# A change to a kernel

A Trainium2 kernel in Tile. Each change is traced through the code before it is run; then its result is given, and at the end why.

## The inputs

The reference program's inputs, by name, type and shape:

~~~text
L0_attn_x: float32 [8, 1024, 256]
L0_attn_w_qkv: float32 [768, 256]
L0_attn_w_proj: float32 [256, 256]
L0_attn_b_proj: float32 [256]
L0_ffn_gate_w: float32 [16, 256]
L0_ffn_gate_b: float32 [16]
L0_ffn_We1: float32 [16, 256, 128]
L0_ffn_be1: float32 [16, 128]
L0_ffn_We2: float32 [16, 128, 256]
L0_ffn_be2: float32 [16, 256]
L0_ffn_We3: float32 [16, 256, 128]
L0_ffn_be3: float32 [16, 128]
L0_ffn_ws1: float32 [256, 256]
L0_ffn_bs1: float32 [256]
L0_ffn_ws2: float32 [256, 256]
L0_ffn_bs2: float32 [256]
L0_ffn_ws3: float32 [256, 256]
L0_ffn_bs3: float32 [256]
~~~

## The kernel

This version passes the check below. Parts that the changes do not touch are left out, as marked.

~~~python
from contextlib import ExitStack
from functools import partial
import concourse.bass as bass
import concourse.tile as tile
from concourse import mybir
from concourse.ap import dram_disjoint_views
from concourse.masks import make_identity
from concourse._compat import with_exitstack
F32 = mybir.dt.float32
I32 = mybir.dt.int32
BF16 = mybir.dt.bfloat16
U32 = mybir.dt.uint32
AF = mybir.ActivationFunctionType
ALU = mybir.AluOpType
AX = mybir.AxisListType
PSUM = bass.MemoryType.PSUM
P = 128
BIG = 3.0e38
LN_EPS = 1e-5
ATTN_EPS = 1.1920928955078125e-07
@with_exitstack
def macaron_kernel(
# ... lines 23 to 39 left out
):
    nc = tc.nc
    B, N, D = x.shape
    E = wexp.shape[1]
    WROW = wexp.shape[2]
    HD = 16
    H = D // HD
    NT = N // P
    NC = D // P
    NS = ws1.shape[1] // P
    TB = 512
    TPB = TB // P
    NB = N // TB
    NG = 4
    EPG = E // NG
    T = B * N
    K = 2
    RB = 256
    NR = RB // P
    CAP = T + P
    DR = D + 8
    SKIP = 1 << 24
    HT = TPB
    VL = 8
    N1 = ((T - N) * K - E * (RB - 1)) // RB // VL * VL
    N2 = -(-((K * T - E) // P + E - NR * N1) // VL) * VL
    NBLK = N1 + N2 // NR
    NBH = -(-max(N1, N2 + 1) // VL) * VL
    MB = T // P
    USUAL = (K * T) // RB + E // NR // 2 + 1
    GC = P // HT
    const = ctx.enter_context(tc.tile_pool(name="const", bufs=1))
    wp = ctx.enter_context(tc.tile_pool(name="weights", bufs=1))
    xpool = ctx.enter_context(tc.tile_pool(name="xres", bufs=4))
    big = ctx.enter_context(tc.tile_pool(name="big", bufs=3))
    mid = ctx.enter_context(tc.tile_pool(name="mid", bufs=3))
    rp = ctx.enter_context(tc.tile_pool(name="route", bufs=1))
    ps_h = ctx.enter_context(tc.tile_pool(name="ps_h", bufs=2, space=PSUM))
    ps_y = ctx.enter_context(tc.tile_pool(name="ps_y", bufs=2, space=PSUM))
    ps_m = ctx.enter_context(tc.tile_pool(name="ps_m", bufs=2, space=PSUM))
    x_v = x.rearrange("b (p j) d -> b p j d", p=P)
    out_v = out.rearrange("b (p j) d -> b p j d", p=P)
    xs_d = tc.dram_tile([E * CAP + RB, DR], F32, name="xs_d")
    xs_views = dram_disjoint_views(xs_d, B * NT * K + E + 2)
    ys_d = tc.dram_tile([K * T, D], F32, name="ys_d")
# ... lines 85 to 88 left out
    def load_x(b, src, pieces=1):
        xt = xpool.tile([P, NT, D], F32, tag="x", name=f"x_{b}")
        n = NT // pieces
        for i in range(pieces):
            nc.sync.dma_start(
                out=xt[:, i * n : (i + 1) * n, :], in_=src[:, i * n : (i + 1) * n, :]
            )
        return xt
    xs = {0: load_x(0, x_v[0], 4)}
    ws1_sb = wp.tile([P, NC, NS * P], F32, name="ws1_sb")
    ws3_sb = wp.tile([P, NC, NS * P], F32, name="ws3_sb")
    ws2_sb = wp.tile([P, NS, D], F32, name="ws2_sb")
    nc.sync.dma_start(out=ws1_sb[:], in_=ws1.rearrange("(c p) i -> p c i", p=P))
    nc.sync.dma_start(out=ws3_sb[:], in_=ws3.rearrange("(c p) i -> p c i", p=P))
    gwT = wp.tile([P, NC, GC], F32, name="gwT")
    nc.vector.memset(gwT[:], 0.0)
    nc.sync.dma_start(out=gwT[:, :, 0:E], in_=gate_wT.rearrange("(c p) e -> p c e", p=P))
    bc = const.tile([P, 2 * NS], F32, name="bc")
# ... lines 107 to 109 left out
    gb = const.tile([P, E], F32, name="gb")
    nc.sync.dma_start(out=gb[:], in_=gate_b.partition_broadcast(P))
    hb2 = const.tile([P, D], F32, name="hb2")
    nc.sync.dma_start(out=hb2[:], in_=bs2.partition_broadcast(P))
    nc.vector.tensor_scalar(hb2[:], hb2[:], 0.5, None, ALU.mult)
    bpj = const.tile([P, D], F32, name="bpj")
    nc.sync.dma_start(out=bpj[:], in_=b_proj.partition_broadcast(P))
    wall = wp.tile([P, E, WROW], F32, name="wall")
    wqk_sb = wp.tile([P, NC, 2 * D], F32, name="wqk_sb")
    wv_sb = wp.tile([P, NC, D], F32, name="wv_sb")
    wproj_sb = wp.tile([P, NC, D], F32, name="wproj_sb")
    HALF = TPB * D
    E_KEPT = E - -(-8 * HALF // WROW)
    def lent(i, name):
        o = E_KEPT * WROW + i * HALF
        return wall.rearrange("p e w -> p (e w)")[:, o : o + HALF]
    def load_experts(lo):
        for g in range(4):
            es = slice(lo + g * (E - lo) // 4, lo + (g + 1) * (E - lo) // 4)
            nc.sync.dma_start(out=wall[:, es, :], in_=wexp[:, es, :])
    def load_late_weights():
        load_experts(0)
        nc.sync.dma_start(out=wqk_sb[:], in_=w_qkT.rearrange("(c p) f -> p c f", p=P))
        nc.sync.dma_start(out=wv_sb[:], in_=w_v.rearrange("(c p) f -> p c f", p=P))
        nc.sync.dma_start(out=wproj_sb[:], in_=w_projT.rearrange("(c p) f -> p c f", p=P))
    ident = const.tile([P, P], F32, name="ident")
    make_identity(nc, ident[:])
    eps_ln = const.tile([P, 1], F32, name="eps_ln")
    nc.gpsimd.memset(eps_ln[:], LN_EPS)
    early = rp.tile([P, 1], F32, tag="rstd", name="early", bufs=2)
    nc.scalar.activation(early[:], eps_ln[:], AF.Sqrt)
    def ramp(n, first, step, name):
        t = const.tile([P, n], F32, name=name)
        nc.gpsimd.iota(
            t[:], pattern=[[step, n]], base=first, channel_multiplier=0,
            allow_small_or_imprecise_dtypes=True,
        )
        return t
    rev = ramp(E, E, -1, "rev")
    eoff = ramp(E, 0, CAP, "eoff")
    iblk = ramp(NBH, 0, 1, "iblk")
    gm1 = ramp(NG, -1, 1, "gm1")
    before = const.tile([P, NG, NG], F32, name="before")
    nc.gpsimd.memset(before[:], 1.0)
    nc.gpsimd.affine_select(
        out=before[:], in_=before[:], pattern=[[-1, NG], [1, NG]],
        compare_op=ALU.is_gt, fill=0.0, base=0, channel_multiplier=0,
    )
    headmask = const.tile([P, P // HD, HD], F32, name="headmask")
    nc.gpsimd.memset(headmask[:], 1.0)
    nc.gpsimd.affine_select(
        out=headmask[:], in_=headmask[:], pattern=[[-HD, P // HD], [0, HD]],
        compare_op=ALU.is_ge, fill=0.0, base=0, channel_multiplier=1,
    )
    nc.gpsimd.affine_select(
        out=headmask[:], in_=headmask[:], pattern=[[HD, P // HD], [0, HD]],
        compare_op=ALU.is_ge, fill=0.0, base=HD - 1, channel_multiplier=-1,
    )
    mask2d = headmask.rearrange("p h d -> p (h d)")
    ones = const.tile([P, P], F32, name="ones")
    nc.gpsimd.memset(ones[:], 1.0)
    ones_c = const.tile([P, P], BF16, name="ones_c")
    nc.gpsimd.memset(ones_c[:], 1.0)
    nlow = const.tile([P, P], BF16, name="nlow")
    nc.gpsimd.memset(nlow[:], -1.0)
    nc.gpsimd.affine_select(
        out=nlow[:], in_=nlow[:], pattern=[[-1, P]], compare_op=ALU.is_ge, fill=0.0,
        base=0, channel_multiplier=1,
    )
    scanm = const.tile([P, E, NT], BF16, name="scanm")
    nc.gpsimd.memset(scanm[:], 1.0)
    nc.gpsimd.memset(scanm[:, :, 0:1], 0.0)
    NXT, NXT_KEPT = 6, 2
    shared_room = {}
    def room(name):
        if "pool" in shared_room:
            shared_room.pop("ctx").close()
        shared_room["ctx"] = ExitStack()
        shared_room["pool"] = shared_room["ctx"].enter_context(
            tc.tile_pool(name=name, bufs=1, reuse_waits="tile")
        )
        shared_room["turn"] = 0
    def half(tag, shape, name, dtype=F32):
        if tag == "xnT":
            n = shared_room["turn"] % NXT
            shared_room["turn"] += 1
            if n < NXT - NXT_KEPT:
                return shared_room["pool"].tile(
                    shape, dtype, tag=tag, name=name, bufs=NXT - NXT_KEPT
                )
            return big.tile(shape, dtype, tag=tag, name=name, bufs=NXT_KEPT)
        return big.tile(shape, dtype, tag=tag, name=name, bufs={"xn": 8, "k": 2}[tag])
    def biases(which):
        room(f"biases{which}")
        b2 = shared_room["pool"].tile([P, E, D], F32, tag="b2", name=f"b2_{which}", bufs=1)
        for g in range(4):
            es = slice(g * E // 4, (g + 1) * E // 4)
            nc.sync.dma_start(out=b2[:, es, :], in_=be2[es, :].partition_broadcast(P))
        shared_room["turn"] = NXT - NXT_KEPT
        return b2
# ... lines 210 to 212 left out
    def layernorm(xt, name, res, width, parts=1):
        n = NT // parts
        for part in range(parts):
            mv = rp.tile([P, n, 2], F32, tag="mv", name=f"mv_{name}_{part}", bufs=2)
            for t in range(n):
                st = rp.tile([P, 6], F32, tag="st", name=f"st_{name}_{part}_{t}", bufs=4)
# ... lines 219 to 222 left out
            rstd = rp.tile([P, n], F32, tag="rstd", name=f"rstd_{name}_{part}", bufs=2)
            nc.scalar.activation(rstd[:], mv[:, :, 1], AF.Sqrt, bias=eps_ln[:])
            nc.vector.reciprocal(rstd[:], rstd[:])
            nmr = rp.tile([P, n], F32, tag="nmr", name=f"nmr_{name}_{part}", bufs=2)
            nc.vector.scalar_tensor_tensor(
                nmr[:], mv[:, :, 0], -1.0, rstd[:], ALU.mult, ALU.mult
            )
            for i in range(n):
                h, t = divmod(part * n + i, HT)
                if t == 0:
                    res.append(half("xn", [P, HT, width], f"xn_{name}_{h}"))
                    if width == D + 1:
                        nc.gpsimd.memset(res[h][:, :, D : D + 1], 1.0)
                nc.scalar.activation(
                    res[h][:, t, 0:D], xt[:, part * n + i, :], AF.Identity,
# ... lines 238 to 241 left out
    def transposed(xns, name, res, places=None):
        for nb, xn in enumerate(xns):
            xnT = places[nb] if places else half("xnT", [P, NC, TB], f"xnT_{name}_{nb}")
            for c in range(NC):
                pt = ps_m.tile([P, TPB, P], F32, tag="m", name=f"pt_{name}_{nb}_{c}")
                for t in range(TPB):
                    nc.tensor.transpose(
                        pt[:, t, :], xn[:, t, c * P : (c + 1) * P], ident[:]
                    )
                nc.scalar.copy(xnT[:, c, :], pt.rearrange("p t n -> p (t n)"))
            res.append(xnT)
            yield
    def tile_of(halves, c, j):
        return halves[j // HT][:, c, (j % HT) * P : (j % HT + 1) * P]
    def pick_first_max(vals, n, name, oh):
        mx = rp.tile([P, NT], F32, tag="mx", name=f"mx_{name}")
        nc.vector.tensor_reduce(mx[:], vals, axis=AX.X, op=ALU.max)
        nc.vector.tensor_tensor(
            oh, vals, mx[:].unsqueeze(2).to_broadcast([P, NT, n]), ALU.is_equal
        )
        nc.vector.tensor_tensor(
            oh, oh, rev[:, E - n : E].unsqueeze(1).to_broadcast([P, NT, n]), ALU.mult
        )
        nc.vector.tensor_reduce(mx[:], oh, axis=AX.X, op=ALU.max)
        nc.vector.tensor_tensor(
            oh, oh, mx[:].unsqueeze(2).to_broadcast([P, NT, n]), ALU.is_equal
        )
    def layernorm_both(xt, name, res):
        for h in range(NB):
            res.append(half("xn", [P, HT, DR], f"xn_{name}_{h}"))
        tiles = [(xt[:, j, :], res[j // HT][:, j % HT, 0:D]) for j in range(NT)]
        mv = rp.tile([P, HT, 2], F32, tag="mv", name=f"mv_{name}", bufs=2)
        sums = rp.tile([P, HT, 2], F32, tag="mv", name=f"sums_{name}", bufs=2)
        rstd = rp.tile([P, NT], F32, tag="rstd", name=f"rstd_{name}", bufs=2)
        nmr = rp.tile([P, NT], F32, tag="nmr", name=f"nmr_{name}", bufs=2)
        one, two = slice(0, HT), slice(HT, NT)
        for t in range(HT):
            st = rp.tile([P, 6], F32, tag="st", name=f"st_{name}_{t}", bufs=4)
            nc.vector.bn_stats(out=st[:], in_=tiles[t][0])
            nc.vector.bn_aggr(out=mv[:, t, :], in_=st[:])
            x_, xn = tiles[HT + t]
            nc.scalar.activation(xn, x_, AF.Identity, accum_out=sums[:, t, 0:1])
            if t % 2:
                yield
        nc.vector.tensor_scalar(nmr[:, two], sums[:, :, 0], -1.0 / D, None, ALU.mult)
        for t in range(HT):
            x_, xn = tiles[HT + t]
            nc.scalar.activation(
                xn, x_, AF.Square, bias=nmr[:, HT + t : HT + t + 1],
                accum_out=sums[:, t, 1:2],
            )
            if t % 2:
                yield
        nc.scalar.activation(rstd[:, one], mv[:, :, 1], AF.Sqrt, bias=eps_ln[:])
        nc.scalar.activation(
            rstd[:, two], sums[:, :, 1], AF.Sqrt, bias=eps_ln[:], scale=1.0 / D
        )
        nc.vector.reciprocal(rstd[:], rstd[:])
        nc.vector.scalar_tensor_tensor(
            nmr[:, one], mv[:, :, 0], -1.0, rstd[:, one], ALU.mult, ALU.mult
        )
        nc.vector.tensor_tensor(nmr[:, two], nmr[:, two], rstd[:, two], ALU.mult)
        for j, (x_, xn) in enumerate(tiles):
            nc.scalar.activation(
                xn, x_, AF.Identity, bias=nmr[:, j : j + 1], scale=rstd[:, j : j + 1]
            )
            if j % HT == HT - 1:
                yield
    def new_base(which):
        base = rp.tile([P, E], F32, tag="base", name=f"base_{which}", bufs=2)
        nc.gpsimd.tensor_copy(base[:], eoff[:])
        return base
    def route(base, which, b, xns, xnT, fine=False):
        name = f"{which}_{b}"
        pgT = ps_m.tile([P, NB, P], F32, tag="m", name=f"pgT_{name}")
        for nb in range(NB):
            for c in range(NC):
                for t in range(HT):
                    g = slice(t * GC, (t + 1) * GC)
                    nc.tensor.matmul(
                        pgT[g, nb, :], gwT[:, c, :], xnT[nb][:, c, t * P : (t + 1) * P],
                        start=(c == 0), stop=(c == NC - 1), tile_position=(0, t * GC),
                    )
        gT = mid.tile([P, NB, P], F32, tag="hb", name=f"gT_{name}", bufs=3)
        nc.scalar.copy(gT[:], pgT[:])
        yield
        pgs = ps_m.tile([P, NT, GC], F32, tag="m", name=f"pg_{name}")
        for nb in range(NB):
            nc.tensor.transpose(
                pgs[:, nb * HT : (nb + 1) * HT, :].rearrange("p t e -> p (t e)"),
                gT[:, nb, :], ident[:],
            )
        pg = pgs[:, :, 0:E]
        sm = rp.tile([P, NT], F32, tag="sm", name=f"sm_{name}")
        pr = rp.tile([P, NT, E], F32, tag="pr", name=f"pr_{name}")
        nc.vector.tensor_reduce(sm[:], pg, axis=AX.X, op=ALU.max)
        nc.vector.tensor_tensor(
            pr[:], pg, sm[:].unsqueeze(2).to_broadcast([P, NT, E]), ALU.subtract
        )
        nc.scalar.activation(pr[:], pr[:], AF.Exp)
        nc.vector.tensor_reduce(sm[:], pr[:], axis=AX.X, op=ALU.add)
        nc.vector.reciprocal(sm[:], sm[:])
        nc.vector.tensor_tensor(
            pr[:], pr[:], sm[:].unsqueeze(2).to_broadcast([P, NT, E]), ALU.mult
        )
        yield
        sc = rp.tile([P, NT, E], F32, tag="sc", name=f"sc_{name}")
        nc.vector.tensor_tensor(
            sc[:], pr[:], gb[:].unsqueeze(1).to_broadcast([P, NT, E]), ALU.add
        )
        pairs = sc.rearrange("p j (q two) -> p (j q) two", two=2)
        npair = NT * E // 2
        hi = rp.tile([P, npair], F32, tag="hi", name=f"hi_{name}")
        lo = rp.tile([P, npair], F32, tag="lo", name=f"lo_{name}")
        nc.vector.tensor_tensor(hi[:], pairs[:, :, 0], pairs[:, :, 1], ALU.max)
        nc.vector.tensor_tensor(lo[:], pairs[:, :, 0], pairs[:, :, 1], ALU.min)
        hv = hi.rearrange("p (g two) -> p g two", two=2)
        lv = lo.rearrange("p (g two) -> p g two", two=2)
        gs = rp.tile([P, NT, NG], F32, tag="gs", name=f"gs_{name}")
        g2 = rp.tile([P, NT * NG], F32, tag="g2", name=f"g2_{name}")
        l2 = rp.tile([P, NT * NG], F32, tag="l2", name=f"l2_{name}")
        gsv = gs.rearrange("p j g -> p (j g)")
        nc.vector.tensor_tensor(l2[:], lv[:, :, 0], lv[:, :, 1], ALU.max)
        nc.vector.tensor_tensor(g2[:], hv[:, :, 0], hv[:, :, 1], ALU.min)
        nc.vector.tensor_tensor(g2[:], g2[:], l2[:], ALU.max)
        nc.vector.tensor_tensor(gsv, hv[:, :, 0], hv[:, :, 1], ALU.max)
        nc.vector.tensor_tensor(gsv, gsv, g2[:], ALU.add)
        yield
        cg = rp.tile([P, NT, NG, NG], F32, tag="cum", name=f"cg_{name}")
        nc.vector.tensor_tensor(
            cg[:], gs[:].unsqueeze(3).to_broadcast([P, NT, NG, NG]),
            gs[:].unsqueeze(2).to_broadcast([P, NT, NG, NG]), ALU.is_ge,
        )
        nc.vector.tensor_tensor(
            cg[:], cg[:], before[:].unsqueeze(1).to_broadcast([P, NT, NG, NG]), ALU.mult
        )
        won = rp.tile([P, NT, NG], F32, tag="won", name=f"won_{name}")
        lost = rp.tile([P, NT, NG], F32, tag="lost", name=f"lost_{name}")
        nc.vector.tensor_reduce(lost[:], cg.rearrange("p j a g -> p j g a"), axis=AX.X, op=ALU.add)
        nc.vector.tensor_reduce(won[:], cg[:], axis=AX.X, op=ALU.add)
        nc.vector.tensor_tensor(lost[:], lost[:], won[:], ALU.subtract)
        nc.vector.tensor_tensor(
            lost[:], lost[:], gm1[:].unsqueeze(1).to_broadcast([P, NT, NG]), ALU.is_ge
        )
        scv = sc.rearrange("p j (g e) -> p (j g) e", e=EPG)
        nc.vector.scalar_tensor_tensor(
            scv,
            lost.rearrange("p j g -> p (j g)").unsqueeze(2).to_broadcast([P, NT * NG, EPG]),
            -BIG, scv, ALU.mult, ALU.add,
        )
        yield
        oh = rp.tile([P, NT, K, E], F32, tag="oh", name=f"oh_{name}")
        rest = rp.tile([P, NT, E], F32, tag="sel", name=f"rest_{name}")
        pick_first_max(sc[:], E, f"{name}a", oh[:, :, 0, :])
        nc.vector.scalar_tensor_tensor(rest[:], oh[:, :, 0, :], -BIG, sc[:], ALU.mult, ALU.add)
        yield
        pick_first_max(rest[:], E, f"{name}b", oh[:, :, 1, :])
        sel = rp.tile([P, E, NT], BF16, tag="sel", name=f"sel_{name}")
        cum = rp.tile([P, E, NT], BF16, tag="cum", name=f"cum_{name}")
# ... lines 401 to 403 left out
        nc.vector.tensor_tensor_scan(
            cum.rearrange("p e j -> p (e j)"), scanm.rearrange("p e j -> p (e j)"),
            sel.rearrange("p e j -> p (e j)"), 0.0, ALU.mult, ALU.add,
        )
        if fine:
            yield
        pr_ = ps_m.tile([P, E * NT + E], F32, tag="m", name=f"prk_{name}")
        nc.tensor.matmul(
            pr_[:, 0 : E * NT], nlow[:], sel.rearrange("p e j -> p (e j)"),
            start=True, stop=False,
        )
        nc.tensor.matmul(
            pr_[:, 0 : E * NT], ones_c[:], cum.rearrange("p e j -> p (e j)"),
            start=False, stop=True,
        )
        nc.tensor.matmul(
            pr_[:, E * NT : E * NT + E], ones_c[:], cum[:, :, NT - 1], start=True, stop=True
        )
        yield
        tmp2 = rp.tile([P, NT, K, E], F32, tag="tmp", name=f"tmpw_{name}")
        nc.vector.tensor_tensor(
            tmp2[:], oh[:], pr[:].unsqueeze(2).to_broadcast([P, NT, K, E]), ALU.mult
        )
        cw = rp.tile([P, NT, K], F32, tag="cw", name=f"cw_{name}", bufs=2)
        nc.vector.tensor_reduce(cw[:], tmp2[:], axis=AX.X, op=ALU.add)
        rk = rp.tile([P, E, NT], F32, tag="sc", name=f"rk_{name}")
        nc.vector.tensor_tensor(
            rk[:], pr_[:, 0 : E * NT].rearrange("p (e j) -> p e j", j=NT),
            base[:].unsqueeze(2).to_broadcast([P, E, NT]), ALU.add,
        )
        nc.vector.tensor_tensor(base[:], base[:], pr_[:, E * NT : E * NT + E], ALU.add)
        tmp = rp.tile([P, NT, K, E], F32, tag="tmp", name=f"tmp_{name}")
        nc.vector.tensor_tensor(
            tmp[:], oh[:],
            rk.rearrange("p e j -> p j e").unsqueeze(2).to_broadcast([P, NT, K, E]),
            ALU.mult,
        )
        row = rp.tile([P, NT, K], F32, tag="row", name=f"row_{name}")
        nc.vector.tensor_reduce(row[:], tmp[:], axis=AX.X, op=ALU.add)
        rowi = rp.tile([P, NT, K], I32, tag="rowi", name=f"rowi_{name}", bufs=2)
        nc.vector.tensor_copy(rowi[:], row[:])
        yield
        for k in range(K):
            for nb in range(NB):
                xn = xns[nb]
                js = slice(nb * HT, (nb + 1) * HT)
                nc.gpsimd.iota(
                    xn[:, :, D:DR], pattern=[[1, HT], [0, DR - D]],
                    base=k * T + b * N + nb * HT, channel_multiplier=NT,
                    allow_small_or_imprecise_dtypes=True,
                )
                nc.gpsimd.tensor_scalar(
                    xn[:, :, D + 1 : D + 2], cw[:, js, k : k + 1], 0.5, None, ALU.mult
                )
                for t in range(HT):
                    j = nb * HT + t
                    v = xs_views[(b * NT + j) * K + k]
                    nc.gpsimd.indirect_dma_start(
                        out=v[:, :],
                        out_offset=bass.IndirectOffsetOnAxis(
                            ap=rowi[:, j, k : k + 1], axis=0
                        ),
                        in_=xn[:, t, :], in_offset=None,
                    )
                    if fine:
                        yield
                if not fine:
                    yield
    def counts(base, name, unit):
        cnt = rp.tile([1, E], F32, tag="cnt", name=f"cnt_{name}", bufs=2)
        nc.vector.tensor_tensor(cnt[:], base[0:1, :], eoff[0:1, :], ALU.subtract)
        nc.vector.tensor_scalar(cnt[:], cnt[:], 1.0 / unit, None, ALU.mult)
        return cnt
    def whole(cnt, name, op):
        more = half("xn", [1, E, MB], f"more_{name}")
        nc.vector.tensor_tensor(
            more[:], cnt[:].unsqueeze(2).to_broadcast([1, E, MB]),
            iblk[0:1, 0:MB].unsqueeze(1).to_broadcast([1, E, MB]), op,
        )
        nblk = rp.tile([1, E], F32, tag="nb", name=f"nb_{name}")
        nc.vector.tensor_reduce(nblk[:], more[:], axis=AX.X, op=ALU.add)
        return nblk
    def listed(nblk, off, name, res, unit):
        end = rp.tile([1, E], F32, tag="end", name=f"end_{name}")
        nc.vector.tensor_tensor_scan(end[:], ones[0:1, 0:E], nblk[:], 0.0, ALU.mult, ALU.add)
        after = half("xn", [1, NBH, E], f"after_{name}", BF16)
        nc.vector.tensor_tensor(
            after[:], iblk[0:1, :].unsqueeze(2).to_broadcast([1, NBH, E]),
            end[:].unsqueeze(1).to_broadcast([1, NBH, E]), ALU.is_ge,
        )
        lists = half("xn", [1, 3, NBH], f"lists_{name}")
        ev, rv, ok = (lists[:, i, :] for i in range(3))
        nc.vector.tensor_reduce(ev, after[:], axis=AX.X, op=ALU.add)
        yield
        step = nblk
        if off is not None:
            step = rp.tile([1, E], F32, tag="step", name=f"step_{name}")
# ... lines 501 to 504 left out
        nc.vector.tensor_tensor(
            after[:], after[:], step[:].unsqueeze(1).to_broadcast([1, NBH, E]), ALU.mult
        )
        nc.vector.tensor_reduce(rv, after[:], axis=AX.X, op=ALU.add)
        yield
        nc.vector.tensor_scalar(ok, ev, float(E), float(unit), ALU.is_lt, ALU.mult)
        nc.vector.tensor_tensor(rv, iblk[0:1, :], rv, ALU.subtract)
        if off is not None:
            nc.vector.tensor_tensor(
                rv, rv, off[:, 0:1].to_broadcast([1, NBH]), ALU.add
            )
        nc.vector.tensor_tensor(rv, rv, ok, ALU.mult)
        nc.vector.scalar_tensor_tensor(rv, ev, float(CAP), rv, ALU.mult, ALU.add)
        if off is not None:
            nc.vector.tensor_copy(rv[:, N2 : N2 + 1], end[:, E - 1 : E])
        rmap = rp.tile([1, NBH], I32, tag="rmap", name=f"rmap_{name}", bufs=2)
        nc.vector.tensor_copy(rmap[:], rv)
        nc.vector.tensor_scalar(ev, ev, float(E - 1), None, ALU.min)
        emap = rp.tile([1, NBH], I32, tag="emap", name=f"emap_{name}", bufs=2)
        nc.vector.tensor_copy(emap[:], ev)
        res.append((emap, rmap))
        yield
    def first_map(base, which):
        name = f"{which}a"
        cnt = counts(base, name, RB)
        nc.vector.tensor_scalar(cnt[:], cnt[:], -1.0, None, ALU.add)
        nblk = whole(cnt, name, ALU.is_ge)
        maps = []
        for _ in listed(nblk, None, name, maps, RB):
            pass
        end = rp.tile([1, E], F32, tag="done", name=f"done_{name}", bufs=2)
        nc.vector.tensor_tensor_scan(end[:], ones[0:1, 0:E], nblk[:], 0.0, ALU.mult, ALU.add)
        nc.vector.tensor_tensor(end[:], end[:], nblk[:], ALU.subtract)
        nc.vector.tensor_scalar(end[:], end[:], -1.0, float(N1), ALU.mult, ALU.add)
        nc.vector.tensor_scalar(end[:], end[:], 0.0, None, ALU.max)
        nc.vector.tensor_tensor(end[:], end[:], nblk[:], ALU.min)
        nc.vector.tensor_scalar(end[:], end[:], float(NR), None, ALU.mult)
        fill = half("xn", [P, DR], f"fill_{which}")
        nc.gpsimd.memset(fill[:], 0.0)
        nc.gpsimd.memset(fill[:, D : D + 1], float(SKIP))
        return maps, end, fill
    def second_map(base, which, maps, done):
        name = f"{which}b"
        last = rp.tile([1, E], I32, tag="last", name=f"last_{which}")
        nc.vector.tensor_copy(last[:], base[0:1, :])
        nblk = whole(counts(base, name, P), name, ALU.is_gt)
        nc.vector.tensor_tensor(nblk[:], nblk[:], done[:], ALU.subtract)
        yield last
        yield from listed(nblk, done, name, maps, P)
    def fill_up(last, fill):
        v = xs_views[B * NT * K + E]
        nc.sync.dma_start(out=v[E * CAP : E * CAP + P, :], in_=fill[:])
        for e in range(E):
            if e % VL == 0:
                _, lv = nc.values_load_multi_w_load_instructions(
                    last[0:1, e : e + VL], engines=[mybir.EngineType.SP],
                    min_val=0, max_val=E * CAP - P,
                    skip_runtime_bounds_check_because="counts of rows are at most all tokens",
                )
            v = xs_views[B * NT * K + e]
# ... lines 565 to 567 left out
    ROUTED = 8
    EARLY = 12
    def behind(routing, base, which, maps, done, fill):
        other = second_map(base, which, maps, done)
        last = next(other)
        yield
        fills = fill_up(last, fill)
        live = True
        while live:
            live = False
            for g in (routing, other, fills):
                if next(g, StopIteration) is not StopIteration:
                    live = True
                    yield
    def blocks(maps, which, routing, steps, between, tail):
        ENG = mybir.EngineType
        W2 = 2 * NC * P + 2
        evals, rvals = {}, {}
        xg, wc, at, xgT, hh = {}, {}, {}, {}, {}
        b2 = biases(which) if which == 0 else None
        def values(i):
            n, lst = (NR, 1) if i >= N1 else (1, 0)
# ... lines 590 to 605 left out
        def begins(i):
            return i % VL == 0 if i < N1 else (i - N1) % (VL // NR) == 0
        def rows(i):
            xg[i] = mid.tile([P, NR, DR], F32, tag="u1", name=f"xg_{which}_{i}", bufs=4)
            if i < N1:
                src = xs_views[B * NT * K + E + 1] if i else xs_d
                nc.sync.dma_start(
                    out=xg[i][:],
                    in_=src[bass.ds(rvals[i][0], RB), :].rearrange("(p s) d -> p s d", s=NR),
                )
                return
            for s in range(NR):
                nc.sync.dma_start(
                    out=xg[i][:, s, :], in_=xs_d[bass.ds(rvals[i][s], P), :]
                )
        def weights(i):
            if i < N1:
                wc[i] = big.tile([P, 1, W2], F32, tag="wc", name=f"wc_{which}_{i}", bufs=3)
            else:
                wc[i] = half("xn", [P, NR, W2], f"wc_{which}_{i}")
            for s, e in enumerate(evals[i]):
                copy = nc.scalar.copy if s else nc.vector.tensor_copy
                copy(wc[i][:, s : s + 1, :], wall[:, bass.ds(e, 1), 0:W2])
        def transpose(i):
            pt = ps_m.tile([P, NC, RB], F32, tag="m", name=f"pxg_{which}_{i}")
            for s in range(NR):
                for c in range(NC):
                    nc.tensor.transpose(
                        pt[:, c, s * P : (s + 1) * P], xg[i][:, s, c * P : (c + 1) * P],
                        ident[:],
                    )
            xgT[i] = mid.tile([P, NC, RB], F32, tag="u2", name=f"xgT_{which}_{i}", bufs=4)
            nc.scalar.copy(xgT[i][:], pt[:])
            at[i] = mid.tile([P, NR, 2], F32, tag="at", name=f"at_{which}_{i}", bufs=8)
            nc.vector.tensor_copy(at[i][:, :, 0:1].bitcast(I32), xg[i][:, :, D : D + 1])
            nc.vector.tensor_copy(at[i][:, :, 1:2], xg[i][:, :, D + 1 : D + 2])
            xg.pop(i)
        def first(i):
            p1 = ps_h.tile([P, RB], F32, tag="p1", name=f"q1_{which}_{i}")
            p3 = ps_h.tile([P, RB], F32, tag="p3", name=f"q3_{which}_{i}")
            w, t = wc.pop(i), xgT.pop(i)
            n = RB // len(evals[i])
            parts = [(s, slice(s * n, (s + 1) * n)) for s in range(RB // n)]
            for pt_, o in ((p1, 0), (p3, NC * P)):
                for s, cs in parts:
                    for c in range(NC):
                        nc.tensor.matmul(
                            pt_[:, cs], w[:, s, o + c * P : o + (c + 1) * P], t[:, c, cs],
                            start=(c == 0), stop=(c == NC - 1),
                        )
            h = mid.tile([P, RB], F32, tag="hb", name=f"hb_{which}_{i}", bufs=3)
            for s, cs in parts:
                nc.scalar.activation(h[:, cs], p1[:, cs], AF.Silu, bias=w[:, s, W2 - 2 : W2 - 1])
                nc.vector.scalar_tensor_tensor(
                    h[:, cs], p3[:, cs], w[:, s, W2 - 1 : W2], h[:, cs], ALU.add, ALU.mult
                )
            hh[i] = h
        def second(i):
            py = ps_y.tile([P, NR, D], F32, tag="y", name=f"qy_{which}_{i}")
            yo = mid.tile([P, NR, D], F32, tag="u3", name=f"yo_{which}_{i}", bufs=4)
            h, a = hh.pop(i), at.pop(i)
            w2s = [wall[:, bass.ds(e, 1), W2 : W2 + D] for e in evals[i]]
            b2c = []
            rest = mid.tile([P, NR], F32, tag="rest", name=f"rest_{which}_{i}", bufs=2)
            for s, e in enumerate(evals[i]):
                copy = nc.scalar.copy if s else nc.vector.tensor_copy
                b2c.append(
                    mid.tile([P, 1, D], F32, tag="ksb", name=f"b2c_{which}_{i}_{s}", bufs=2)
                )
                copy(b2c[s][:], b2[:, bass.ds(e, 1), :])
            for s in range(NR):
                nc.tensor.matmul(
                    py[:, s : s + 1, :], h[:, s * P : (s + 1) * P], w2s[s % len(w2s)],
                    start=True, stop=True,
                )
            for s in range(NR):
# ... lines 682 to 685 left out
                )
                nc.gpsimd.indirect_dma_start(
                    out=ys_views[i * NR + s][:, :],
                    out_offset=bass.IndirectOffsetOnAxis(
                        ap=a[:, s, 0:1].bitcast(I32), axis=0
                    ),
                    in_=yo[:, s, :], in_offset=None,
                    bounds_check=K * T - 1, oob_is_err=False,
                )
        AHEAD = 5
        TURNED = 2
        BEHIND = 2
        def pipeline(lo, hi):
# ... lines 699 to 710 left out
            if hi < lo + AHEAD:
                transpose(lo)
            if b2 is None:
                b2 = biases(which)
            weights(lo)
            weights(lo + 1)
            transpose(lo + 1)
            for i in range(lo, hi + BEHIND):
# ... lines 719 to 729 left out
                if i >= lo + BEHIND:
                    second(i - BEHIND)
                if lo == 0 and i <= hi:
                    next(steps, None)
                    for act in between.get(i, ()):
                        act()
        with tc.manual_schedule():
            pipeline(0, USUAL)
            _, (mv,) = nc.values_load_multi_w_load_instructions(
                maps[1][1][0:1, N2 : N2 + 1],
                engines=[ENG.SP, ENG.DVE, ENG.PE, ENG.Activation, ENG.Pool],
                min_val=0, max_val=N2,
                skip_runtime_bounds_check_because="there are at most so many half blocks",
            )
            tail()
            with tc.If(mv > (USUAL - N1) * NR):
                pipeline(USUAL, NBLK)
    def hidden(xnT, s, h, name):
        p1 = ps_h.tile([P, TB], F32, tag="p1", name=f"p1_{name}_{s}")
        p3 = ps_h.tile([P, TB], F32, tag="p3", name=f"p3_{name}_{s}")
# ... lines 750 to 756 left out
        nc.vector.scalar_tensor_tensor(
            h[:], p3[:], bc[:, NS + s : NS + s + 1], h[:], ALU.add, ALU.mult
        )
    def add_bias(xh):
        nc.vector.tensor_tensor(
            xh, xh, hb2[:].unsqueeze(1).to_broadcast([P, HT, D]), ALU.add
        )
    def outputs(xh, hs, name):
        for t0 in range(0, TPB, 2):
            py = ps_y.tile([P, 2, D], F32, tag="y", name=f"py_{name}_{t0}")
# ... lines 767 to 772 left out
            nc.vector.scalar_tensor_tensor(
                xh[:, t0 : t0 + 2, :], py[:], 0.5, xh[:, t0 : t0 + 2, :], ALU.mult, ALU.add
            )
            yield
    def spare(name):
        return big.tile([P, TB], F32, tag="wc", name=name, bufs=3)
    def half_of(xt, nb):
        return xt[:, nb * HT : (nb + 1) * HT, :]
    def shared_units(xt, xnT, name, late_bias=False):
        for nb in range(NB):
# ... lines 783 to 786 left out
            for s in range(NS):
                if late_bias and nb == 0:
                    hs.append(spare(f"hs_{name}_{nb}_{s}"))
                else:
                    hs.append(
                        mid.tile([P, TB], F32, tag="u2", name=f"hs_{name}_{nb}_{s}", bufs=4)
# ... lines 793 to 798 left out
    def combine(which, b, xt):
        for j in range(0, NT, 2):
            for k in range(K):
                y = mid.tile([P, 2, D], F32, tag="u1", name=f"y_{which}_{b}_{j}_{k}", bufs=4)
                nc.sync.dma_start(out=y[:], in_=ys_v[k, b, :, j : j + 2, :])
                nc.vector.tensor_tensor(
                    xt[:, j : j + 2, :], xt[:, j : j + 2, :], y[:], ALU.add
                )
            yield
    def attention_k(b, axn, axnT):
# ... lines 809 to 812 left out
        pgs = [
            ps_h.tile([P, D + 1], F32, tag="p3", name=f"pgs_{b}_{c}") for c in range(NC)
        ]
        for j in range(NT):
# ... lines 817 to 819 left out
            pk = ps_h.tile([P, 2, D], F32, tag="p1", name=f"pk_{b}_{j}")
# ... lines 821 to 833 left out
        gk = big.tile([P, NC, D + 1], F32, tag="wc", name=f"gk_{b}", bufs=3)
# ... lines 835 to 838 left out
    def attention_q(b, xt):
# ... lines 840 to 843 left out
        dg = mid.tile([P, NC, P], F32, tag="hb", name=f"dg_{b}", bufs=3)
        for c in range(NC):
            nc.vector.tensor_scalar(
                dg[:, c, :], ident[:], gk[:, c, D : D + 1], None, ALU.mult
            )
        pks = ps_y.tile([P, D], F32, tag="y", name=f"pks_{b}")
        for c in range(NC):
            nc.tensor.matmul(
                pks[:, c * P : (c + 1) * P], ones[:], dg[:, c, :], start=True, stop=True
            )
        ksb = mid.tile([P, D], F32, tag="ksb", name=f"ksb_{b}", bufs=2)
        nc.scalar.copy(ksb[:], pks[:])
        pgt = ps_m.tile([P, NC, D], F32, tag="m", name=f"pgt_{b}")
# ... lines 857 to 861 left out
        gs = big.tile([P, NC, D], F32, tag="wc", name=f"gsum_{b}", bufs=3)
# ... lines 863 to 865 left out
        for nb in range(NB):
            den = rp.tile([P, HT, H], F32, tag="den", name=f"den_{b}_{nb}", bufs=1)
            qk = lent(2 * NB + nb, "qk").rearrange("p (j d) -> p j d", d=D)
            nc.vector.tensor_tensor(
                qk, qh[nb], ksb[:].unsqueeze(1).to_broadcast([P, HT, D]), ALU.mult
            )
            nc.vector.tensor_reduce(
                den[:], qk.rearrange("p j (h d) -> p j h d", d=HD), axis=AX.X, op=ALU.add
            )
            nc.vector.tensor_scalar(den[:], den[:], ATTN_EPS, None, ALU.add)
            nc.vector.reciprocal(den[:], den[:])
            qv = qh[nb].rearrange("p j (h d) -> p j h d", d=HD)
            nc.vector.tensor_tensor(
                qv, qv, den[:].unsqueeze(3).to_broadcast([P, HT, H, HD]), ALU.mult
            )
            yield
        cm = mid.tile([P, NC, P], F32, tag="hb", name=f"cm_{b}", bufs=3)
        for c2 in range(NC):
            pcx = ps_y.tile([P, P], F32, tag="y", name=f"pcx_{b}_{c2}")
            for c in range(NC):
# ... lines 886 to 888 left out
                )
            nc.vector.tensor_tensor(cm[:, c2, :], pcx[:], mask2d, ALU.mult)
        mm = big.tile([P, NC, D], F32, tag="wc", name=f"mm_{b}", bufs=3)
        for c2 in range(NC):
            pm = ps_y.tile([P, D], F32, tag="y", name=f"pm_{b}_{c2}")
            nc.tensor.matmul(pm[:], cm[:, c2, :], wproj_sb[:, c2, :], start=True, stop=True)
            nc.scalar.copy(mm[:, c2, :], pm[:])
        yield
# ... lines 897 to 900 left out
        for j in range(0, NT, 2):
            pp = ps_y.tile([P, 2, D], F32, tag="y", name=f"pp_{b}_{j}")
# ... lines 903 to 910 left out
    def part(gen, n):
        for _ in range(n):
            next(gen, None)
            yield
    def run(*gens):
        live = [g for g in gens if g is not None]
        while live:
            for g in list(live):
                if next(g, StopIteration) is StopIteration:
                    live.remove(g)
    def weave(many, few):
        run(many and groups(many, 5), few and groups(few, 2))
    def groups(gen, n):
        live = True
        while live:
            for _ in range(n):
                live = live and next(gen, StopIteration) is not StopIteration
            if live:
                yield
    xns, xnTs = {}, {}
    def normed(which, b):
        xns[b], xnTs[b] = [], []
        parts = NT // 2 if (which, b) == (0, 0) else 1
        if which or b == 0:
            yield from layernorm(xs[b], f"f{which}_{b}", xns[b], DR, parts)
        else:
            yield from layernorm_both(xs[b], f"f{which}_{b}", xns[b])
        yield from transposed(xns[b], f"f{which}_{b}", xnTs[b])
    LATE = 3
    base = new_base(0)
    begun = {}
    def routed(b):
        yield from normed(0, b)
        if b == B - 1:
            begun["maps"] = first_map(base, 0)
        routing = route(base, 0, b, xns.pop(b), xnTs[b], b == B - 1)
        if b == B - 1:
            begun["routing"] = routing
            routing = part(routing, ROUTED)
        yield from routing
    def all_shared():
        for s in range(B - 1):
            yield from shared_units(xs[s], xnTs.pop(s), f"s0_{s}")
            if s < B - LATE:
                nc.sync.dma_start(out=xk_d[s][:], in_=xs.pop(s)[:])
    UNITS = NB * (NS + TPB // 2)
    work = all_shared()
    for r in range(B + 1):
# ... lines 959 to 962 left out
        n = 0 if r == 0 else UNITS // 2 if r == 1 else UNITS if r < B else 2 * UNITS
        weave(routed(r) if r < B else None, part(work, n))
    maps, done, fill = begun["maps"]
    last = begun["routing"]
    steps = behind(last, base, 0, maps, done, fill)
    tc.no_sync_barrier()
    def park(b, j):
        nc.sync.dma_start(out=xk_d[b][:, j : j + 1, :], in_=xs[b][:, j : j + 1, :])
    def fetch(b, j):
        if j == 0:
            xs[b] = xpool.tile([P, NT, D], F32, tag="x", name=f"xf_{b}")
        nc.sync.dma_start(out=xs[b][:, j : j + 1, :], in_=xk_d[b][:, j : j + 1, :])
    def by_block(acts):
        res = {}
        for i, a in enumerate(acts):
            res.setdefault(VL + i * (USUAL - 2 * VL) // len(acts), []).append(a)
        return res
    def steps_of(gen, n):
        for _ in range(n):
            next(gen)
# ... lines 983 to 987 left out
    s = B - 1
    late = shared_units(xs[s], xnTs.pop(s), f"s0_{s}", True)
    blocks(maps, 0, last, steps, by_block(moves), partial(steps_of, late, NS))
    for b in range(B - LATE, B - 1):
        xs.pop(b)
    tc.no_sync_barrier()
    room("rows1")
    base = new_base(1)
    axns, products, last = {}, {}, []
    def begin(b):
        axns[b] = ([], [])
        adds = combine(0, b, xs[b])
        norm = layernorm(xs[b], f"a{b}", axns[b][0], D + 1, NT // 2 if b == 0 else 1)
        for _ in adds:
            yield
            if b == 0:
                next(norm)
        yield from norm
        yield from transposed(axns[b][0], f"a{b}", axns[b][1])
    def finish(b):
# ... lines 1008 to 1014 left out
        if b == B - 1:
            last.extend(first_map(base, 1))
        routing = route(base, 1, b, xns.pop(b), xnTs[b], b == B - 1)
        if b == B - 1:
            last.append(routing)
            routing = part(routing, ROUTED)
        yield from routing
    for r in range(B + 3):
        s = r - 4
        run(
            late if r == 0 else None,
            finish(r - 3) if r >= 3 else None,
            attention_q(r - 2, xs[r - 2]) if 2 <= r <= B + 1 else None,
            begin(r) if r < B else None,
            shared_units(xs[s], xnTs.pop(s), f"s1_{s}") if s >= B - LATE else None,
        )
        if 1 <= r <= B:
# ... lines 1032 to 1042 left out
    NH = len(own)
# ... lines 1044 to 1046 left out
    def reload_part(b, nb, c):
        if c == 0:
            xnTs[b].append(half("xnT", [P, NC, TB], f"xnTr_{b}_{nb}"))
        nc.sync.dma_start(out=xnTs[b][nb][:, c, :], in_=xt_d[b][nb][:, c, :])
    def fetch_half(b, nb, t):
        if t == 0:
            xh[b, nb] = half("k", [P, HT, D], f"xf_{b}_{nb}")
        j = nb * HT + t
        nc.sync.dma_start(out=xh[b, nb][:, t : t + 1, :], in_=xk_d[b][:, j : j + 1, :])
    def halves(b):
        for nb in range(NB):
            xh[b, nb] = half_of(xs[b], nb)
    def first(h, s):
        if s == 0:
            hs[h] = []
        b, nb = own[h]
        name = f"hs_s1_{h}_{s}"
        hs[h].append(mid.tile([P, TB], F32, tag="u1", name=name, bufs=4) if h else spare(name))
        hidden(xnTs[b][nb], s, hs[h][s], f"s1_{h}")
    def first_half():
        for s in range(NS):
            first(0, s)
# ... lines 1069 to 1071 left out
        partial(reload_part, 0, nb, c) for nb in range(NB) for c in range(NC)
    ]
    maps, done, fill, routing = last
    blocks(
        maps, 1, routing, behind(routing, base, 1, maps, done, fill), by_block(moves), first_half
    )
    waiting = [(b, nb) for b in range(B - LATE, B) for nb in range(NB)]
# ... lines 1079 to 1083 left out
    def load_ys(u):
        b, nb = order[u]
        for k in range(K):
            ys[u, k] = half("xn", [P, HT, D], f"y_1_{u}_{k}")
            nc.sync.dma_start(
                out=ys[u, k][:], in_=ys_v[k, b, :, nb * HT : (nb + 1) * HT, :]
            )
    def store(key, what):
        left[key].discard(what)
        if left[key]:
            return
        b, nb = key
        if key != own[-1]:
            nc.gpsimd.dma_start(out=half_of(out_v[b], nb), in_=xh[key][:])
        if b >= B - LATE and nb == NB - 1 and todo:
            n = todo.pop(0)
            xs[n] = load_x(n, xk_d[n])
            halves(n)
    def add_ys(u):
        x_ = xh[order[u]]
        for k in range(K):
            nc.vector.tensor_tensor(x_[:], x_[:], ys.pop((u, k))[:], ALU.add)
        if u + 4 < len(order):
            load_ys(u + 4)
        store(order[u], "y")
    def reload(b):
        for nb in range(NB):
            for c in range(NC):
                reload_part(b, nb, c)
    room("rows2")
    AT_HAND = NXT // NB
    with tc.manual_schedule():
# ... lines 1116 to 1125 left out
        for h in range(NH):
# ... lines 1127 to 1129 left out
            for s in range(max(NS, len(adds))):
                if h + 1 < NH and s < NS:
                    first(h + 1, s)
                for a in adds[s : s + 1]:
                    add_ys(a)
            b, nb = own[h]
            if nb == NB - 1 and b + AT_HAND < B - LATE:
                reload(b + AT_HAND)
            add_bias(xh[b, nb][:])
            for i, _ in enumerate(outputs(xh[b, nb], hs.pop(h), f"s1_{h}")):
                if h == NH - 1:
                    js = slice(nb * HT + 2 * i, nb * HT + 2 * i + 2)
                    nc.sync.dma_start(
                        out=out_v[b][:, js, :], in_=xh[b, nb][:, 2 * i : 2 * i + 2, :]
                    )
            store(own[h], "s")
        assert u == len(order) and not any(left.values())
_SHAPE = (8, 1024, 256)
def kernel(**inputs):
# ... lines 1149 to 1153 left out
    E, NS = f("be1").shape[0], f("bs1").shape[0] // P
    D = f("We1").shape[1]
# ... lines 1156 to 1162 left out
        axis=2,
# ... lines 1164 to 1184 left out
    for name, v in given.items():
        v = _np.ascontiguousarray(v)
        arrays[f"in_{name}_dram"] = v
        args.append(
            nc.dram_tensor(
# ... lines 1190 to 1192 left out
    args.append(nc.dram_tensor("out_0_dram", _SHAPE, F32, kind="ExternalOutput").ap())
# ... lines 1194 to 1198 left out
~~~

## The check

Each version is built for the chip and then run in the instruction-level simulator with its race detector on. The run must end, and the outputs must be finite and agree with the reference within bounds. A version can fail by a data race, a semaphore race, a deadlock, NaN or inf, wrong values, a read of memory that it has not written, or a refusal by the build. The simulator fills memory that was never written with NaN and refuses most reads of bytes that still belong to an earlier tile. Tile gives a tile its slot at its first write; tiles of one tag take their slots in the order in which the code first writes them, while other ready work may be reordered; a deadlock over slots is found when the kernel is built.

## Change 1, to the kernel above

~~~diff
--- before.py
+++ after.py
@@ -311,6 +311,11 @@
         base = rp.tile([P, E], F32, tag="base", name=f"base_{which}", bufs=2)
         nc.gpsimd.tensor_copy(base[:], eoff[:])
         return base
+    place = const.tile([P, NT, K], F32, name="place")
+    nc.gpsimd.iota(
+        place[:], pattern=[[1, NT], [T, K]], base=0, channel_multiplier=NT,
+        allow_small_or_imprecise_dtypes=True,
+    )
     def route(base, which, b, xns, xnT, fine=False):
         name = f"{which}_{b}"
         pgT = ps_m.tile([P, NB, P], F32, tag="m", name=f"pgT_{name}")
@@ -358,7 +363,7 @@
         hv = hi.rearrange("p (g two) -> p g two", two=2)
         lv = lo.rearrange("p (g two) -> p g two", two=2)
         gs = rp.tile([P, NT, NG], F32, tag="gs", name=f"gs_{name}")
-        g2 = rp.tile([P, NT * NG], F32, tag="g2", name=f"g2_{name}")
+        g2 = rp.tile([P, NT * NG], F32, tag="won", name=f"g2_{name}")
         l2 = rp.tile([P, NT * NG], F32, tag="l2", name=f"l2_{name}")
         gsv = gs.rearrange("p j g -> p (j g)")
         nc.vector.tensor_tensor(l2[:], lv[:, :, 0], lv[:, :, 1], ALU.max)
@@ -424,8 +429,9 @@
         nc.vector.tensor_tensor(
             tmp2[:], oh[:], pr[:].unsqueeze(2).to_broadcast([P, NT, K, E]), ALU.mult
         )
-        cw = rp.tile([P, NT, K], F32, tag="cw", name=f"cw_{name}", bufs=2)
-        nc.vector.tensor_reduce(cw[:], tmp2[:], axis=AX.X, op=ALU.add)
+        cw = rp.tile([P, NT, K, 2], F32, tag="cw", name=f"cw_{name}", bufs=2)
+        nc.vector.tensor_scalar(cw[:, :, :, 0], place[:], float(b * N), None, ALU.add)
+        nc.vector.tensor_reduce(cw[:, :, :, 1], tmp2[:], axis=AX.X, op=ALU.add)
         rk = rp.tile([P, E, NT], F32, tag="sc", name=f"rk_{name}")
         nc.vector.tensor_tensor(
             rk[:], pr_[:, 0 : E * NT].rearrange("p (e j) -> p e j", j=NT),
@@ -447,14 +453,9 @@
             for nb in range(NB):
                 xn = xns[nb]
                 js = slice(nb * HT, (nb + 1) * HT)
-                nc.gpsimd.iota(
-                    xn[:, :, D:DR], pattern=[[1, HT], [0, DR - D]],
-                    base=k * T + b * N + nb * HT, channel_multiplier=NT,
-                    allow_small_or_imprecise_dtypes=True,
-                )
-                nc.gpsimd.tensor_scalar(
-                    xn[:, :, D + 1 : D + 2], cw[:, js, k : k + 1], 0.5, None, ALU.mult
-                )
+                if k == 0:
+                    nc.gpsimd.memset(xn[:, :, D + 2 : DR], 0.0)
+                nc.gpsimd.tensor_copy(xn[:, :, D : D + 2], cw[:, js, k, :])
                 for t in range(HT):
                     j = nb * HT + t
                     v = xs_views[(b * NT + j) * K + k]
@@ -638,7 +639,9 @@
             nc.scalar.copy(xgT[i][:], pt[:])
             at[i] = mid.tile([P, NR, 2], F32, tag="at", name=f"at_{which}_{i}", bufs=8)
             nc.vector.tensor_copy(at[i][:, :, 0:1].bitcast(I32), xg[i][:, :, D : D + 1])
-            nc.vector.tensor_copy(at[i][:, :, 1:2], xg[i][:, :, D + 1 : D + 2])
+            nc.vector.tensor_scalar(
+                at[i][:, :, 1:2], xg[i][:, :, D + 1 : D + 2], 0.5, None, ALU.mult
+            )
             xg.pop(i)
         def first(i):
             p1 = ps_h.tile([P, RB], F32, tag="p1", name=f"q1_{which}_{i}")
~~~

### Trace

1. Hunks in order.
 - `place`: new const tile [P, NT, K] F32, filled once by a Pool iota.
 - `g2` moves from tag "g2" to tag "won" in `rp` (bufs=1).
 - `cw` grows to [P, NT, K, 2]. VectorE writes `place + b*N` in column 0 and the reduced weight in column 1.
 - In the scatter loop, the iota and the halving `tensor_scalar` go. A Pool memset of `xn[:, :, D + 2 : DR]` comes in at k == 0, and a Pool copy of two columns for each k.
 - In `transpose(i)`, the copy into `at[i][:, :, 1:2]` becomes a multiply by 0.5.

 No PSUM tile and no explicit semaphore is touched.

2. Are the row numbers the same? `_SHAPE` gives B=8, N=1024, D=256, so NT=8, T=8192, HT=4, DR=264. The removed iota gave `k*T + b*N + nb*HT + t + NT*p`. The new sum is `p*8 + j + k*8192`, plus `b*1024`, with j = nb*4 + t.
 - First trip (p=0, j=0, k=0, b=0): 0 in both.
 - Middle trip (p=5, nb=1, t=2, k=1, b=3): old 8192+3072+4+2+40 = 11310; new 40+6+8192+3072 = 11310.
 - Last trip (p=127, j=7, k=1, b=7): 1016+7+8192+7168 = 16383 = K*T−1.

 All are below 2^24, where the Trainium skill's VectorE page says the fp32 datapath is exact. The iota step of 8192 is smaller than the CAP=8320 step that `eoff` uses through the same call, and it fits a signed 16-bit field.

3. Who writes `place` before it is read? The iota stands in the kernel body ahead of every call of `route`. The reader is `nc.vector.tensor_scalar(cw[:, :, :, 0], place[:], ...)`, so Tile records a Pool-to-Vector read-after-write on a named tile. The const pool has a slot for each name, and no printed line rebinds `place` (`places` in `transposed` is a parameter). Nothing writes it again.

4. Can sharing "won" lose data or deadlock? With bufs=1 the first writes run `g2` (min of `hv`), then `won` (reduce of `cg`), then the next batch's `g2`. The last read of `g2` is `nc.vector.tensor_tensor(gsv, gsv, g2[:], ALU.add)`, before the yield that precedes `cg`. `won` is first written after `cg`, and its last read is `lost - won`, well before the next route starts. Batch 0 gives g2, won; batch 1 gives g2, won; batch 7 the same.

 Could two routes interleave? Each `routed(b)` is consumed in its own `weave` turn, and the part of batch 7 deferred past `ROUTED` lies beyond both tiles. Release never needs an instruction that follows the waiting write, and both shapes hold 32 floats.

5. Where does the deferred part of the last route begin? The yields come after `gT`, `pr`, `gsv`, `lost`, `rest`, the `fine` one, the prefix matmuls and `rowi`: eight. `ROUTED = 8`, so `cw` and `rowi` are emitted before `blocks`, and the manual schedule receives only the scatter loop. The diff changes no yield, so `steps` keeps its alignment with the blocks.

6. `cw` writes. Both writers are VectorE on SBUF fp32. Column 0 is floats 0, 2, 4, … and column 1 is floats 1, 3, 5, …; they are disjoint. `tmp2` [P, 8, 2, 16] reduced on X gives [P, 8, 2], the shape of `cw[:, :, :, 1]`. The accumulation is fp32. Every one of the 32 floats per partition is written before Pool reads. With bufs=2 the slot for batch b+2 waits for the Pool copies of batch b, which depend on nothing later than their own scatters.

7. Scatter rows: is any column unwritten? Layernorm writes 0..255. At k=0 the memset writes 258..263 (`D + 2 : DR`) and the copy writes 256..257, for nb=0 and again for nb=1, each ahead of its own four DMAs. At k=1 only 256..257 change and 258..263 keep zero from the same tile. So all 264 floats of `in_=xn[:, t, :]` are written on all four trips, for both the `layernorm` and `layernorm_both` tiles. The caller inside `finish` is left out.

8. Does the k=1 copy overtake the k=0 DMAs? Same-queue issue is no order of completion. The copy at k=1 writes `xn[:, :, D : D + 2]`, which the k=0 DMAs read through `xn[:, t, :]`. These are accesses of one tile, so Tile's write-after-read tracking makes Pool wait for those DMA semaphores. The removed iota carried a wait over the same bytes, and the new copy takes that role. A DMA's read of the copy's output likewise waits for the copy's completion.

9. Pool neighbours. The Trainium skill's GPSIMD page warns that Q7 cores do not synchronise between consecutive instructions. Memset and copy write disjoint columns, and each core uses its own 16 partitions. The copy's source `cw` comes from VectorE, ordered by a cross-engine dependency. Both operands are [P, 4, 2] fp32 in SBUF; Pool touches no PSUM.

10. Is the weight still halved exactly once? The scatter now carries the full weight in column 257. The only printed reader is `xg[i][:, :, D + 1 : D + 2]`, now multiplied by 0.5 into `at[i][:, :, 1:2]`. A power-of-two scale gives the same float at either point. The use in `second` is partly left out, but it receives the same `at` value. Fill rows have weight 0 and row number SKIP in column 256, so they stay out of bounds and are skipped. Column 256 still goes through the unchanged float-to-int copy. No printed line reads columns 258..263.

11. Space. `place` costs 64 B, `cw` grows by 2 × 64 B, and "g2" gives back 128 B: net +64 B per partition. The total is large, so it is estimated with E=16 (four experts per group from the two pairings), WROW=770 and NS=2, the last two inferred from hidden shapes.
 - `wall` 49280, `xres` 32768.
 - `big`: 33792 + 8192 + 6240 + 8192 = 56416.
 - Shared room: 16384.
 - `mid`: 8448 + 8192 + 8192 + 3072 + 2048 + 320 = 30272.
 - Other weights: 14592.
 - `const`: about 5000. `route`: about 8060.

 The sum before the change is about 212770 of about 212,800 B, leaving some tens of bytes. Adding 64 B may still just fit, though left-out tiles could narrow this. The slack is next to nothing, so the space refusal is the one fault not excluded by a printed line.

12. New `at` instruction: VectorE, one SBUF input, fp32 immediate, output [P, 2, 1] beside the int column. It replaces a copy at the same place with the same operands, so the manual order and waits are as before. `xg.pop(i)` follows both reads.

13. Weighing. Values agree element by element, every scattered column is written, and the shared tag alternates without overlap. The riskiest new access is the k=1 `tensor_copy` into `xn` while k=0 scatters may still read it; the tracked access `in_=xn[:, t, :]` closes it. What remains is the thin space margin, with net growth of 64 B. The version is expected to pass.

Verdict before the run: it passes the check (chance of passing: 90 in 100).

### Result

The version passed the check.

## Why change 1 passed

A near version read memory that it had not written, or went out of bounds:

~~~text
RuntimeError: Attempt to read data for sbuf tensor xn_f1_0_0_6771 (id: 1124) accessed memory that's potentially conflicting with
  - wc_0_63_5487 (line 201, id: 906)
~~~

From that version to this one:

~~~diff
--- before.py
+++ after.py
@@ -454,5 +454,5 @@
                 xn = xns[nb]
                 js = slice(nb * HT, (nb + 1) * HT)
-                if k == 0 and which == 0:
+                if k == 0:
                     nc.gpsimd.memset(xn[:, :, D + 2 : DR], 0.0)
                 nc.gpsimd.tensor_copy(xn[:, :, D : D + 2], cw[:, js, k, :])
~~~

The change could most easily have broken in the eight tail columns of each `xn` row. The removed iota wrote all of `xn[:, :, D:DR]`, columns 256..263, on every trip. The new `nc.gpsimd.tensor_copy(xn[:, :, D : D + 2], cw[:, js, k, :])` writes only 256 and 257, while the scatter `in_=xn[:, t, :]` still reads all 264. What keeps it right is `if k == 0: nc.gpsimd.memset(xn[:, :, D + 2 : DR], 0.0)`, which fills 258..263 of every tile in both passes before its first DMA.

The near version added `and which == 0`. Its second-pass tiles got no memset, and the message names one: `xn_f1_0_0` against `wc_0_63`. The printed code links the pair. `half` puts both under tag "xn", and block 63 is at least N1 = 40 (with E = 16), so its `wc` takes that tag. That tile holds 2 × 514 = 1028 floats, which cover columns 258..263 of the first three of the four 264-float rows. They were still wc's bytes.

The rule is from the check: most reads of bytes that still belong to an earlier tile are refused. The near fault on a chip: not run. No printed arithmetic uses those columns, so stale values there would likely do no harm.

The trace in hindsight. The forecast was right. Step 7 decided it: memset plus copy cover 256..263 before each tile's four DMAs, in both passes. It did not mention that the slot had held a `wc` tile, and step 13 named another access as riskiest.

Step 10 is false in "No printed line reads columns 258..263": the scatter `in_=xn[:, t, :]` reads them, as step 7 says, and `rows` loads whole DR-wide rows. Only arithmetic leaves them unused.

Step 11 rested on inferred WROW and NS and on estimates for `const` and `route`; the pass settles that the build found room. Step 7 left the caller inside `finish` open; the near message shows that second-pass tiles reach this scatter.

To carry over. When a full-width write of a tile's tail is replaced by a narrow write plus a one-time fill, check that the fill runs for every new tile in every pass before any full-row read, since tiles of other names may share the tag.
